# A change to a kernel

A Trainium2 kernel in raw Bass. Each change is traced through the code before it is run; then its result is given, and at the end why.

## The inputs

The reference program's inputs, by name, type and shape:

~~~text
x: float32 [64, 128, 128]
adj: float32 [64, 128, 128]
nodemask: bool [64, 128]
L0_gnn_W1: float32 [128, 128]
L0_gnn_b1: float32 [128]
L0_gnn_W2: float32 [128, 128]
L0_gnn_b2: float32 [128]
L0_gnn_eps: float32 [1]
L1_gnn_W: float32 [128, 256]
L1_gnn_b: float32 [128]
L2_gnn_weight: float32 [128, 128]
L2_gnn_bias: float32 [128]
L3_gnn_W1: float32 [256, 128]
L3_gnn_b1: float32 [128]
L3_gnn_W2: float32 [128, 128]
L3_gnn_b2: float32 [128]
L3_gnn_gamma: float32 [128]
L3_gnn_beta: float32 [128]
~~~

## The kernel

This version passes the check below. Parts that the changes do not touch are left out, as marked.

~~~python
import concourse.bass as bass
from concourse import mybir
from contextlib import ExitStack
from functools import partial
P = 128
B = 64
GROUP = 2
GROUPS = B // GROUP
SLOTS = 4
ROUNDS = GROUPS // SLOTS
PERIOD = 24.2
APART = PERIOD / SLOTS
AGES1 = 4
# ... lines 14 to 16 left out
ELL = 4
CSR = 2
SLOT_W = ELL * P
CSR_W = CSR * P
CAPACITY = CSR_W
CH = 384
TILES = CH // P
ALL_CHUNKS = -(-P * P // CH)
# ... lines 25 to 34 stand in the diff
    ALU = mybir.AluOpType
    ACT = mybir.ActivationFunctionType
    AX = mybir.AxisListType
    hh_s = nc.dram_tensor("hh_scratch", (GROUPS, P, GROUP * 2 * P), f32).ap()
    res_s = nc.dram_tensor("res_scratch", (GROUPS, P, GW), f32).ap()
    ot_s = nc.dram_tensor("ot_scratch", (GROUPS, P, GW), bf16).ap()
    ctx = ExitStack()
    with ctx:
        def sb(name, shape, dt=f32):
            return ctx.enter_context(nc.sbuf_tensor(name, shape, dt))
        def sem(name):
            return ctx.enter_context(nc.semaphore(name))
        front = sb("front", [P, FRONT_W])
        back = sb("back", [P, BACK_W])
        C = {n: front[:, i * P:(i + 1) * P] for i, n in enumerate(FRONT)}
# ... lines 50 to 55 stand in the diff
        minus = sb("minus", [P, GROUP])
        l2w = sb("l2w", [P, P])
        l2b = sb("l2b", [P, P])
        tri = sb("tri", [P, P], bf16)
        diff = sb("diff", [P, P], bf16)
        ones_b = sb("ones_b", [P, P], bf16)
        zeros = sb("zeros", [P, P])
        tq = sb("tq", [P, P], bf16)
        edge_i = sb("edge_i", [P, CH], i32)
        edge = sb("edge", [P, CH])
        edge1 = sb("edge1", [P, CH])
        edge7 = sb("edge7", [P, CSR_W])
        ident3 = sb("ident3", [P, ELL - 1, P], f32r)
        odd = sb("odd", [P, ELL - 1, P], bf16)
        place = sb("place", [P, ELL])
        listed_i = sb("listed_i", [P, CSR], i32)
        listed = sb("listed", [P, CSR])
        scaled_id = sb("scaled_id", [P, P])
        eps_col = sb("eps_col", [P, 1])
        mask8 = sb("mask8", [P, B], u8)
        mask = sb("mask", [P, B])
        diag = sb("diag", [P, B])
        seeds = sb("seeds", [P, 12])
        w2mean = sb("w2mean", [P, 1])
        w2c = sb("w2c", [P, P])
# ... lines 81 to 87 stand in the diff
        K4, K2 = range(SLOTS), range(2)
        def slots(name, width=P, dt=f32):
            return [sb(f"{name}{k}", [P, GROUP, width], dt) for k in K4]
        X, AT = slots("X"), slots("AT")
        A = slots("A")
# ... lines 93 to 98 left out
        t = [slots(f"t{l}_") for l in range(3)]
        xn = [slots(f"x{l + 1}_") for l in range(3)]
# ... lines 101 to 118 left out
        flaw = sb("flaw", [P, B + GROUPS], bf16)
# ... lines 120 to 135 left out
        S = [sb(f"S{q}", [P, GROUP, CSR_W], f32r) for q in K2]
        T = [sb(f"T{q}", [P, GROUP, CSR_W], f32r) for q in K2]
# ... lines 138 to 196 left out
        aS_ps = bank[4][:, 0:CH]
        aY_ps = bank[5][:, 0:CH].rearrange("p (t f) -> p t f", t=TILES)
        aO_ps = bank[7][:, 0:P]
        aoff_ps = bank[6][:, 0:B]
        def first_tiles(buf):
            return buf[:, 0:CH].rearrange("p (t f) -> p t f", t=TILES)
        def run(ap):
            return ap.rearrange("p a f -> p (a f)")
        aS, aT, abegun = run(S[0][:, :, :])[:, 0:CH], run(T[0][:, :, :])[:, 0:CH], run(begun[0][:, :, :])[:, 0:CH]
        aHu, aHl, apos = gHu[0][:, 0, :], gHl[0][:, 0, :], Qp[0][:, 0, :]
        aST, asq = ST[0][:, 0:TILES, :], sqE[0][:, 0:TILES, :]
        aWS, ayn, ahT = ym[0][:, 0, 0:TILES, :], yC[0][:, 0:TILES, :], hE[0][:, 0:CH]
        assum, aesd, aerstd = ssum[0][:, 0:TILES], esd[0][:, 0:TILES], erstd[0][:, 0:TILES]
# ... lines 210 to 215 stand in the diff
        s_diag = sem("diag_loaded")
        s_setp = sem("pool_setup_done")
        s_diff = sem("diagonal_of_diff")
        s_ident = sem("identities_placed")
        s_v = sem("vector_setup_steps")
        s_scaled = sem("scaled_identity_ready")
        s_bias = sem("biases_split")
        s_tables = sem("edge_tables_ready")
        s_center = sem("layer2_centered")
        x_loaded = [sem(f"x_loaded{k}") for k in K4]
        a_loaded = [sem(f"a_loaded{k}") for k in K4]
        at_loaded = [sem(f"at_loaded{k}") for k in K4]
# ... lines 228 to 235 left out
        s = {n: sem(n) for n in names}
        stored = [sem(f"group_stored{k}") for k in K4]
        ot_stored = [sem(f"ot_stored{k}") for k in K4]
        cnt_ready = sem("cnt_ready")
        count_psum = sem("count_psum")
        most_done = sem("most_done")
        off_ready = sem("off_ready")
        most_ready = sem("most_ready")
        got_loaded = [sem(f"got_loaded{q}") for q in K2]
        gh_loaded = [sem(f"gh_loaded{q}") for q in K2]
        gres_loaded = [sem(f"gres_loaded{q}") for q in K2]
# ... lines 247 to 251 left out
        b = {n: sem("u_" + n) for n in names3}
        out_stored = [sem(f"out_stored{q}") for q in K2]
# ... lines 254 to 259 left out
        a["stored"] = sem("graph_stored")
        def after(engine, name, n):
            engine.wait_ge(a[name], UNITS + n)
        SLOT_STORED = ROUNDS * 2 * 16 + 1
        def staggered(stages, r, counts, ages):
            times = [(at + APART * k, i, k) for i, (at, _) in enumerate(stages) for k in K4]
            for at, i, k in sorted((at % PERIOD, i, k) for at, i, k in times):
                age = int((stages[i][0] + APART * k) // PERIOD)
                assert age < AGES1
                if age in ages:
                    stages[i][1](k, r - age, counts[age][k])
        def count(r):
# ... lines 272 to 284 stand in the diff
                    for n in counts[age]:
                        engine.wait_ge(x_loaded[0], n)
                staggered(stages, r, counts, range(AGES1))
        def wait_past(engine, semaphore, n):
            if not isinstance(n, int) or n > 0:
                engine.wait_ge(semaphore, n)
        T3 = {"idx": 0, "T": 2.44, "spu": 3.82, "hs": 6.51, "beg": 7.08, "Qp": 7.27, "rows": 8.02, "spl": 8.21, "kS": 11.23, "V": 11.89,
              "g0": 12.34, "T2": 14.04, "r0": 14.78, "cols": 15.16, "gc": 15.34, "kST": 15.55, "g1": 15.81, "rc": 16.63, "r1": 17.9,
# ... lines 293 to 305 left out
        def passage(dense, edges, once=()):
            plan = [(at, 0, i, 0, stage) for i, (at, stage) in enumerate(once)]
# ... lines 308 to 312 left out
            for i, (at, stage) in enumerate(edges):
                for q in K2:
                    for p in range(AGES):
                        if p + int((at + PERIOD3 / 2 * q) // PERIOD3) < AGES:
                            u = 2 * p + q
                            then = PERIOD3 / 2 * u + at
# ... lines 319 to 321 left out
        def units(engine, stages, counted=()):
# ... lines 323 to 325 left out
            with engine.Fori(AGES, last) as p:
                counts = {d: engine.snap(2 * p + 1 + d) for d in range(-2 * AGES, 2)}
                for d in counted:
                    engine.wait_ge(s["a0_ready"], counts[d])
                flow(stages, p, counts.get, range(AGES))
            for late in range(AGES):
                flow(stages, last + late, constant(last + late), range(late, AGES))
        def every_graph(engine, body):
            with engine.Fori(0, GROUPS) as p:
                for h in K2:
                    body(p, h, p * 2 + h)
# ... lines 337 to 348 stand in the diff
                    load(X[k][:, :, :], x_d, SLOTS * (r + 1) + k, x_loaded[k])
            def next_at(k, r, n):
                if not is_last(r):
                    sp.wait_ge(s["sums_psum"], n)
                    sp.wait_ge(s["ai_done"], n)
                    sp.wait_ge(s["ot_ready"], n)
                    sp.wait_ge(s["unlike_done"], n)
                    load(AT[k][:, :, :], at_d, SLOTS * (r + 1) + k, at_loaded[k])
            def next_a(k, r, n):
                if not is_last(r):
                    sp.wait_ge(s["xT_psum"], n)
                    load(A[k][:, :, :], a_d, SLOTS * (r + 1) + k, a_loaded[k])
            def keep(buf, dst, ready, kept):
                def stage(k, r, n):
                    sp.wait_ge(s_const, 16)
                    sp.wait_ge(s[ready], n)
                    sp.dma_start(dst[bass.ds(SLOTS * r + k, 1), :, :].rearrange("o p c -> p (o c)"),
                                 run(buf[k][:, :, :])).then_inc(kept[k], 16)
                return stage
            def load_ot(u, q):
                sp.dma_start(run(gOT[q][:, :, :]), ot_s[bass.ds(u, 1), :, :].rearrange("o p c -> p (o c)")).then_inc(got_loaded[q], 16)
            def load_h(u, q):
                sp.dma_start(run(gH[q][:, :, :]), hh_s[bass.ds(u, 1), :, :].rearrange("o p c -> p (o c)")).then_inc(gh_loaded[q], 16)
            def load_res(u, q):
                sp.dma_start(run(gRES[q][:, :, :]), res_s[bass.ds(u, 1), :, :].rearrange("o p c -> p (o c)")).then_inc(gres_loaded[q], 16)
            def first_units():
                for q in K2:
                    sp.wait_ge(ot_stored[q], 17)
                    load_ot(q, q)
                for q in K2:
                    sp.wait_ge(stored[q], 33)
# ... lines 380 to 394 left out
            def store(q, u, count):
                sp.wait_ge(b["out_ready"], count())
                sp.dma_start(out_d[bass.ds(u * GROUP, GROUP), :, :].rearrange("g p f -> p g f"), y4[q][:, :, :]).then_inc(out_stored[q], 16)
            dense_stages = [(24.2, next_a), (25.28, next_x), (25.66, next_at), (26.27, keep(ot, ot_s, "ot_ready", ot_stored)),
# ... lines 399 to 403 left out
            for k in K4:
                sp.wait_ge(stored[k], SLOT_STORED)
                sp.wait_ge(ot_stored[k], ROUNDS * 16 + 1)
            sp.wait_ge(most_ready, 1)
            fullest = sp.value_load(most_i[0:1, 0:1], min_val=0, max_val=P * P)
            with sp.If(fullest > CAPACITY):
                for q in K2:
                    sp.wait_ge(out_stored[q], UNITS // 2 * 16 + 1)
                def load_adj(g):
                    sp.dma_start(aA[:, :], a_g[bass.ds(g, 1), :, :].rearrange("o p c -> p (o c)")).then_inc(a["A_loaded"], 16)
# ... lines 414 to 417 left out
                after(sp, "counted", B)
                def graph(p, h, g):
                    load_adj(g)
                    sp.dma_start(gH[0][:, h, :], hh_s[bass.ds(p, 1), :, h * 2 * P:(h + 1) * 2 * P].rearrange("o p c -> p (o c)")).then_inc(a["in_loaded"], 16)
                    sp.dma_start(aAT[:, :], at_g[bass.ds(g, 1), :, :].rearrange("o p c -> p (o c)")).then_inc(a["in_loaded"], 16)
                    sp.dma_start(gRES[0][:, h, :], res_s[bass.ds(p, 1), :, h * P:(h + 1) * P].rearrange("o p c -> p (o c)")).then_inc(a["res_loaded"], 16)
                    after(sp, "out_ready", g + 1)
                    sp.dma_start(out_d[bass.ds(g, 1), :, :].rearrange("o p c -> p (o c)"), ay4).then_inc(a["stored"], 16)
                every_graph(sp, graph)
                sp.wait_ge(a["stored"], 16 * B + 1)
            for q in K2:
# ... lines 429 to 469 stand in the diff
                nc.gpsimd.tensor_tensor(A0[k][:, :, :], A[k][:, :, :], spread_rows(scaled_id[:, :]), ALU.add).then_inc(s["a0_ready"], 1)
            def add_identity(k, r, n):
                pool.wait_ge(at_loaded[k], 16 * r + 16)
                wait_past(pool, s["gT_psum"], n - SLOTS)
                nc.gpsimd.tensor_tensor(AD[k][:, :, :], AT[k][:, :, :], spread_rows(ident[:, :]), ALU.add).then_inc(s["ai_done"], 1)
            def scale_adj(k, r, n):
                pool.wait_ge(s["ai_done"], n)
                pool.wait_ge(s["dis_ready"], n)
                nc.gpsimd.tensor_tensor(AD[k][:, :, :], AD[k][:, :, :], spread_cols(dis[:, k, :]), ALU.mult).then_inc(s["ad_ready"], 1)
            def mark_edges(k, r, n):
                pool.wait_ge(at_loaded[k], 16 * r + 16)
                pool.wait_ge(ot_stored[k], 16 * r + 1)
                nc.gpsimd.tensor_tensor(ot[k][:, :, :], AT[k][:, :, :], spread_rows(ident[:, :]), ALU.subtract).then_inc(s["ot_ready"], 1)
            def find_holes(k, r, n):
                pool.wait_ge(s_setp, 3)
                pool.wait_ge(s["sums_ready"], n)
                nc.gpsimd.tensor_scalar(hole[:, k, :], deg[:, k, :], -1.0, None, ALU.is_equal).then_inc(s["hole_found"], 1)
            def keep_counts(k, r, n):
                pool.wait_ge(s["hole_found"], n)
                nc.gpsimd.tensor_tensor(found[:, bass.ds(SLOTS * r + k, 1), :].rearrange("p o c -> p (o c)"), deg[:, k, :], hole[:, k, :], ALU.add).then_inc(s["found_ready"], 1)
            def guard_root(k, r, n):
                pool.wait_ge(s["dis0_done"], n)
                wait_past(pool, s["t2_done"], n - SLOTS)
                nc.gpsimd.tensor_tensor(dis[:, k, :], dis0[:, k, :], hole[:, k, :], ALU.subtract).then_inc(s["dis_ready"], 1)
            def negate_mean(k, r, n):
                pool.wait_ge(s["var1"], n)
                wait_past(pool, s["shift1"], n - SLOTS)
                nc.gpsimd.tensor_tensor(mean1[k][:, :], mv[1][k][:, :, 0], minus[:, :], ALU.mult).then_inc(s["mean1"], 1)
            def make_shift(k, r, n):
                pool.wait_ge(s["mean1"], n)
                pool.wait_ge(s["rstd1"], n)
                wait_past(pool, s["x2_ready"], n - SLOTS)
                nc.gpsimd.tensor_tensor(shift1[k][:, :], mean1[k][:, :], rstd[1][k][:, :], ALU.mult).then_inc(s["shift1"], 1)
            def add_bias2(k, r, n):
# ... lines 504 to 506 left out
                wait_past(pool, s["t2_done"], n - SLOTS)
                nc.gpsimd.tensor_tensor(xb[k][:, :, :], xn[1][k][:, :, :], spread_rows(l2b[:, :]), ALU.add).then_inc(s["xb_ready"], 1)
# ... lines 509 to 520 left out
            def add_ends(q, u, count):
                pool.wait_ge(gh_loaded[q], (u - q) * 8 + 16)
                wait_past(pool, b["HE1_psum"], count(2))
                nc.gpsimd.tensor_tensor(hs[q][:, :, :], gH[q][:, :, 0:P], gH[q][:, :, P:2 * P], ALU.add).then_inc(b["hs_ready"], 1)
            def add_halves(q, u, count):
                pool.wait_ge(b["ymE0_ready"], count())
                pool.wait_ge(b["ymE1_ready"], count())
                nc.gpsimd.tensor_tensor(half[:, :, :, :], ym[q][:, :, 0:2, :], ym[q][:, :, 2:4, :], ALU.add).then_inc(b["half_done"], 1)
            def add_pairs(q, u, count):
                pool.wait_ge(b["half_done"], count())
                wait_past(pool, b["tot_ready"], count(2))
                nc.gpsimd.tensor_tensor(accE[q][:, :, :], half[:, :, 0, :], half[:, :, 1, :], ALU.add).then_inc(b["accE_ready"], 1)
            def times_gamma(q, u, count):
                pool.wait_ge(b["tot_ready"], count())
                nc.gpsimd.tensor_tensor(tot[q][:, :, :], tot[q][:, :, :], spread_rows(C["gamma"]), ALU.mult).then_inc(b["gout_done"], 1)
            def add_residual(q, u, count):
# ... lines 537 to 539 left out
                nc.gpsimd.tensor_tensor(tout[q][:, :, :], tot[q][:, :, :], gRES[q][:, :, :], ALU.add).then_inc(b["tout_ready"], 1)
            def weights(q, u, count):
# ... lines 542 to 547 left out
                nc.gpsimd.tensor_tensor(wE[q][:, :], erstd[q][:, :], fits[:, bass.ds(u, 1), :].rearrange("p o d -> p (o d)"), ALU.mult).then_inc(b["wE_ready"], 1)
            def out_mean(q, u, count):
                pool.wait_ge(b["omv_ready"], count())
                wait_past(pool, b["oshift_ready"], count(2))
                nc.gpsimd.tensor_tensor(omean[q][:, :], omv[q][:, :, 0], minus[:, :], ALU.mult).then_inc(b["omean_ready"], 1)
            def out_shift(q, u, count):
                pool.wait_ge(b["omean_ready"], count())
                pool.wait_ge(b["orstd_done"], count())
                wait_past(pool, b["out_ready"], count(2))
                nc.gpsimd.tensor_tensor(oshift[q][:, :], omean[q][:, :], orstd[q][:, :], ALU.mult).then_inc(b["oshift_ready"], 1)
            dense_stages = [(3.9, add_scaled), (20.34, add_identity), (20.37, mark_edges), (26.78, find_holes), (28.51, keep_counts), (33.57, negate_mean),
# ... lines 559 to 565 stand in the diff
            fullest = pool.value_load(most_i[0:1, 0:1], min_val=0, max_val=P * P)
            with pool.If(fullest > CAPACITY):
                def graph(p, h, g):
                    after(pool, "in_loaded", 32 * g + 32)
                    nc.gpsimd.tensor_tensor(halves(aHu), halves(gH[0][:, h, :]), spread_rows(zeros[:, :]), ALU.add).then_inc(a["split_up"], 1)
                    after(pool, "split_up", g + 1)
                    nc.gpsimd.tensor_tensor(aHl, gH[0][:, h, :], aHu.bitcast(f32), ALU.subtract).then_inc(a["split_done"], 1)
                    nc.gpsimd.tensor_tensor(aATs[:, 0, :], aAT[:, :], zeros[:, :], ALU.add).then_inc(a["at_high"], 1)
# ... lines 574 to 576 left out
                    nc.gpsimd.tensor_tensor(aATs[:, 1, :], rest[:, :], zeros[:, :], ALU.add).then_inc(a["at_middle"], 1)
                    after(pool, "at_middle", g + 1)
                    nc.gpsimd.tensor_tensor(aATs[:, 2, :], rest[:, :], aATs[:, 1, :], ALU.subtract).then_inc(a["at_split"], 1)
                    after(pool, "O_ready", g + 1)
                    nc.gpsimd.tensor_tensor(agout, aosb, C["gamma"], ALU.mult).then_inc(a["gamma_done"], 1)
                    after(pool, "gamma_done", g + 1)
                    after(pool, "res_loaded", 16 * g + 16)
                    nc.gpsimd.tensor_tensor(atout, agout, gRES[0][:, h, :], ALU.add).then_inc(a["t_done"], 1)
# ... lines 585 to 594 stand in the diff
            act.wait_ge(s_setp, 2)
            def ln_std(layer):
                def stage(k, r, n):
                    act.wait_ge(s[f"var{layer}"], n)
                    nc.scalar.activation(std[layer][k][:, :], mv[layer][k][:, :, 1], ACT.Sqrt, bias=eps_col[:, 0:1]).then_inc(s[f"std{layer}"], 1)
                return stage
            def evict(src, dst, wait, done, func=ACT.Copy, **kw):
                def stage(k, r, n):
                    act.wait_ge(s[wait], n)
                    nc.scalar.activation(dst[k][:, :, :], src, func, **kw).then_inc(s[done], 1)
                return stage
            def root_rowsum(k, r, n):
                act.wait_ge(s["found_ready"], n)
                wait_past(act, s["dis0_done"], n - SLOTS)
                nc.scalar.activation(rsq[:, k, :], found[:, bass.ds(SLOTS * r + k, 1), :].rearrange("p o c -> p (o c)"), ACT.Sqrt, bias=ones_f[:, 0:1]).then_inc(s["rsq_ready"], 1)
            def keep_sums(k, r, n):
                wait_past(act, s["res_ready"], n - SLOTS)
                wait_past(act, s["found_ready"], n - SLOTS)
                wait_past(act, s["rdeg_ready"], n - SLOTS)
# ... lines 614 to 626 left out
            def keep_hh(k, r, n):
                act.wait_ge(stored[k], 32 * r + 1)
                act.wait_ge(s["hh_psum"], n)
                nc.scalar.activation(hh[k][:, :, :], hh_ps, ACT.Copy).then_inc(s["hh_ready"], 1)
            def store_ot(k, r, n):
                act.wait_ge(s["ot_ready"], n)
                act.dma_start(ot_s[bass.ds(SLOTS * r + k, 1), :, :].rearrange("o p c -> p (o c)"), run(ot[k][:, :, :])).then_inc(ot_stored[k], 16)
            def identities():
# ... lines 635 to 662 left out
            def hidden_ell(g):
                def stage(q, u, count):
                    act.wait_ge(b[f"HE{g}_psum"], count())
                    wait_past(act, b[f"YE{g}_psum"], count(1))
                    nc.scalar.activation(hE[g][:, :], HE_ps, ACT.Relu, bias=C["L3_b1"]).then_inc(b[f"hE{g}_ready"], 1)
                return stage
            def hidden_csr(q, u, count):
                act.wait_ge(b["HC_psum"], count())
                wait_past(act, b["YC_psum"], count(1))
                nc.scalar.activation(hC[:, :], run(HC_ps), ACT.Relu, bias=C["L3_b1"]).then_inc(b["hC_ready"], 1)
            def square_ell(g):
                def stage(q, u, count):
# ... lines 675 to 682 left out
            def spread(q, u, count):
# ... lines 684 to 687 left out
                nc.scalar.activation(esd[q][:, :], ssum[q][:, :], ACT.Sqrt, bias=eps_col[:, 0:1], scale=invp).then_inc(b["esd_ready"], 1)
            def out_std(q, u, count):
                act.wait_ge(b["omv_ready"], count())
                wait_past(act, b["orstd_done"], count(2))
                nc.scalar.activation(ostd[q][:, :], omv[q][:, :, 1], ACT.Sqrt, bias=eps_col[:, 0:1]).then_inc(b["ostd_ready"], 1)
            def apply_out(q, u, count):
                act.wait_ge(b["oshift_ready"], count())
                act.wait_ge(out_stored[q], (u - q) * 8 + 1)
                for g in K2:
                    last = nc.scalar.activation(y4[q][:, g, :], tout[q][:, g, :], ACT.Identity, bias=oshift[q][:, g:g + 1],
                                                scale=orstd[q][:, g:g + 1])
                last.then_inc(b["out_ready"], 1)
            dense_stages = [(6.13, keep_hT), (9.59, relu_u), (18.14, ln_std(0)), (22.88, keep_xT), (25.51, keep_sums), (26.81, keep_p), (29.16, root_rowsum),
                     (32.43, ln_std(1)), (34.71, apply1), (37.63, keep_gT), (44.5, ln_std(2)), (46.32, apply2), (51.26, keep_x3T),
                     (54.46, keep_hh)]
# ... lines 703 to 709 stand in the diff
            fullest = act.value_load(most_i[0:1, 0:1], min_val=0, max_val=P * P)
            with act.If(fullest > CAPACITY):
                def graph(p, h, g):
                    with act.Fori(0, ALL_CHUNKS) as c:
                        n = g * ALL_CHUNKS + c + 1
# ... lines 715 to 719 left out
                        nc.scalar.activation(ahT, aH_ps, ACT.Relu, bias=C["L3_b1"]).then_inc(a["hT_ready"], 1)
# ... lines 721 to 723 left out
                        nc.scalar.activation(aesd, assum, ACT.Sqrt, bias=eps_col[:, 0:1], scale=invp).then_inc(a["sd_ready"], 1)
# ... lines 725 to 729 left out
                    nc.scalar.activation(ostd[0][:, 0:1], omv[0][:, 0, 1:2], ACT.Sqrt, bias=eps_col[:, 0:1]).then_inc(a["ostd_ready"], 1)
                every_graph(act, graph)
        @block.vector
        def _(dve):
            step = [0]
            def then(ins):
# ... lines 736 to 765 stand in the diff
                nc.vector.tensor_scalar(b2mean[:, :], b2mean[:, :], invp, None, ALU.mult)
                then(nc.vector.tensor_scalar(w2mean[:, :], w2mean[:, :], invp, None, ALU.mult))
                nc.vector.tensor_scalar(row_out, row, b2mean[:, 0:1], None, ALU.subtract)
                then(nc.vector.tensor_scalar(matrix_out, matrix, w2mean[:, 0:1], None, ALU.subtract))
            def center_layer2():
                center(C["L2_b"], C["L2_W"], l2b[:, :], l2w[:, :])
                nc.vector.memset(seeds[:, 11:12], 0.0).then_inc(s_center, 1)
# ... lines 773 to 785 stand in the diff
                    for g in range(GROUP):
                        last = nc.vector.bn_stats(stats[layer][k][:, g, :], t[layer][k][:, g, :])
                    last.then_inc(s[f"stats{layer}"], 1)
                def ln_var(k, r, n):
                    dve.wait_ge(s_const, 16)
# ... lines 791 to 804 left out
            def find_flaws(k, r, n):
                dve.wait_ge(at_loaded[k], 16 * r + 16)
                wait_past(dve, s["unlike_done"], n - 2)
                nc.vector.scalar_tensor_tensor(run(unlike[k % 2][:, :, :]), flat(AT[k]), 1.0, flat(AT[k]), ALU.is_equal, ALU.not_equal,
                                               accum_out=flawed[:, bass.ds(SLOTS * r + k, 1)]).then_inc(s["unlike_done"], 1)
            def sum0(k, r, n):
                dve.wait_ge(x_loaded[k], 16 * r + 16)
# ... lines 812 to 816 left out
            def degrees(k, r, n):
                dve.wait_ge(s["sums_ready"], n)
                wait_past(dve, s["z_done"], n - SLOTS)
# ... lines 820 to 843 left out
            stats1, var1, rstd1, _ = layer_norm(1)
            stats2, var2, rstd2, _ = layer_norm(2)
# ... lines 846 to 886 left out
            def sums_ell(g):
                def stage(q, u, count):
# ... lines 889 to 900 left out
            def weigh_ell(g):
                def stage(q, u, count):
                    dve.wait_ge(b["wE_ready"], count())
                    wait_past(dve, b["half_done"], count(2))
                    nc.vector.tensor_tensor(ym[q][:, g, :, :], YE_ps[g], spread_last(wE[q][:, g * ELL:(g + 1) * ELL]), ALU.mult).then_inc(b[f"ymE{g}_ready"], 1)
                return stage
            def weigh_csr(q, u, count):
                dve.wait_ge(b["wE_ready"], count())
                wait_past(dve, b["O_psum"], count(2))
                nc.vector.tensor_tensor(yC[q][:, :, :], YC_ps, spread_last(wE[q][:, 2 * ELL:ROWS3]), ALU.mult).then_inc(b["yC_ready"], 1)
            def total(q, u, count):
# ... lines 912 to 914 left out
                nc.vector.tensor_tensor(tot[q][:, :, :], O_ps, accE[q][:, :, :], ALU.add).then_inc(b["tot_ready"], 1)
# ... lines 916 to 920 left out
            def out_var(q, u, count):
                dve.wait_ge(s_const, 16)
# ... lines 923 to 931 left out
                nc.vector.reciprocal(orstd[q][:, :], ostd[q][:, :]).then_inc(b["orstd_done"], 1)
            dense_stages = [(5.48, find_flaws), (14.94, sum0), (15.62, stats0), (16.57, var0), (19.4, rstd0), (20.43, apply0), (26.49, degrees), (27.21, sum1a),
                     (28.48, sum1b), (30.57, stats1), (31.6, inverse_root), (31.93, var1), (32.89, rstd1), (39.51, sum2),
                     (41.27, stats2), (42.85, var2), (44.78, rstd2)]
# ... lines 936 to 942 stand in the diff
            fullest = dve.value_load(most_i[0:1, 0:1], min_val=0, max_val=P * P)
            with dve.If(fullest > CAPACITY):
                nc.vector.tensor_scalar(edge1[:, :], edge[:, :], 1.0, None, ALU.add)
                def mark(n):
                    after(dve, "A_loaded", 16 * n)
                    nc.vector.tensor_scalar(nz[:, :], aA[:, :], 0.0, None, ALU.not_equal).then_inc(a["nz_done"], 1)
                    after(dve, "nz_done", n)
                with dve.Fori(0, B) as g:
                    mark(g + 1)
                    nc.vector.tensor_reduce(cntf[:, bass.ds(g, 1)], nz[:, :], AX.X, ALU.add).then_inc(a["counted"], 1)
                after(dve, "counted", B)
# ... lines 954 to 957 left out
                def graph(p, h, g):
# ... lines 959 to 961 left out
                    nc.vector.tensor_tensor_scan(rank[:, :], nz[:, :], zeros[:, :], 0.0, ALU.add, ALU.add).then_inc(a["rank_done"], 1)
                    after(dve, "rank_done", g + 1)
                    nc.vector.scalar_tensor_tensor(pos32[:, :], rank[:, :], goff[:, 0:1], nz[:, :], ALU.add, ALU.mult).then_inc(a["shifted"], 1)
                    with dve.Fori(0, ALL_CHUNKS) as c:
# ... lines 966 to 968 left out
                        nc.vector.tensor_scalar(abegun, edge[:, :], goff[:, 0:1], None, ALU.is_ge).then_inc(a["begun_ready"], 1)
# ... lines 970 to 975 left out
                        nc.vector.tensor_tensor(aWS, aM_ps, aST, ALU.mult).then_inc(a["WS_ready"], 1)
                        after(dve, "sq_ready", n)
                        nc.vector.tensor_reduce(assum, asq, AX.X, ALU.add).then_inc(a["ssum_ready"], 1)
# ... lines 979 to 982 left out
                        nc.vector.tensor_scalar(goff[:, :], goff[:, :], float(CH), None, ALU.subtract).then_inc(a["shifted"], 1)
                        after(dve, "O_psum", n)
                        nc.vector.tensor_tensor(acc[:, :], acc[:, :], aO_ps, ALU.add).then_inc(a["acc_done"], 1)
# ... lines 986 to 989 left out
                    dve.wait_ge(s_const, 16)
# ... lines 991 to 993 left out
                    nc.vector.reciprocal(orstd[0][:, 0:1], ostd[0][:, 0:1]).then_inc(a["orstd_done"], 1)
                    after(dve, "orstd_done", g + 1)
                    dve.wait_ge(a["stored"], 16 * g + 1)
                    nc.vector.tensor_scalar(ay4, atout, omv[0][:, 0, 0:1], orstd[0][:, 0:1], ALU.subtract, ALU.mult).then_inc(a["out_ready"], 1)
# ... lines 998 to 1005 stand in the diff
                for g in range(GROUP):
                    last = nc.tensor.matmul(out[:, g, :], lhs(g), rhs(g), start=bias is None,
                                            stop=bias is None or g == GROUP - 1)
                last.then_inc(s[done], 1)
            l3_w = back[:, P * BACK.index("L3_W1a"):P * (BACK.index("L3_W1a") + 2)]
            def hidden0(k, r, n):
                pe.wait_ge(s["a0_ready"], n)
                pe.wait_ge(x_loaded[k], 16 * r + 16)
# ... lines 1014 to 1019 stand in the diff
                wait_past(pe, s["sums_ready"], n - 1)
                pe.wait_ge(at_loaded[k], 16 * r + 16)
                for g in range(GROUP):
                    last = nc.tensor.matmul(sums_ps[:, g, :], AT[k][:, g, :], beta1[:, :], start=True, stop=True)
                last.then_inc(s["sums_psum"], 1)
            def mlp0b(k, r, n):
                if isinstance(r, int) and r == 0:
# ... lines 1027 to 1029 left out
                products(y_ps, lambda g: rT[k][:, g, :], lambda g: C["L0_W2"], "y_psum", bias=bias0)
# ... lines 1031 to 1037 left out
            def project1(k, r, n):
                if isinstance(r, int) and r == 0:
                    pe.wait_ge(s_const, 16)
# ... lines 1041 to 1100 left out
            def gather_ell(g):
                def stage(q, u, count):
# ... lines 1103 to 1135 left out
            def mlp_ell(g):
                def stage(q, u, count):
# ... lines 1138 to 1161 left out
            dense_stages = [(5.87, hidden0), (7.19, mlp0a), (12.19, mlp0b), (21.57, count_row), (22.18, turn1), (24.73, project1), (36.61, aggregate2),
# ... lines 1163 to 1210 left out
def kernel(x, adj, nodemask, L0_gnn_W1, L0_gnn_b1, L0_gnn_W2, L0_gnn_b2, L0_gnn_eps, L1_gnn_W, L1_gnn_b,
           L2_gnn_weight, L2_gnn_bias, L3_gnn_W1, L3_gnn_b1, L3_gnn_W2, L3_gnn_b2, L3_gnn_gamma, L3_gnn_beta):
    import numpy as np
    import concourse.bacc as bacc
    from concourse.bass_utils import run_bass_kernel_spmd
    x, adj = np.asarray(x), np.asarray(adj)
    def grouped(a):
        return np.ascontiguousarray(a.reshape(GROUPS, GROUP, P, P).transpose(0, 2, 1, 3).reshape(GROUPS, P, GW))
    adj_t = np.ascontiguousarray(adj.transpose(0, 2, 1))
    w1 = np.asarray(L1_gnn_W)
    w3 = np.asarray(L3_gnn_W1)
    def rows(*vectors):
# ... lines 1223 to 1243 stand in the diff
~~~

## The check

Each version is built for the chip and then run in the instruction-level simulator with its race detector on. The run must end, and the outputs must be finite and agree with the reference within bounds. A version can fail by a data race, a semaphore race, a deadlock, NaN or inf, wrong values, a read of memory that it has not written, or a refusal by the build. The simulator fills memory that was never written with NaN and refuses most reads of bytes that still belong to an earlier tile.

## Change 1, to the kernel above

~~~diff
--- before.py
+++ after.py
@@ -25,10 +25,10 @@
 LN_EPS = 1e-5
 FRONT = ["L0_W1", "L0_W2", "L0_b2"]
 BACK = ["L1_WaT", "L1_WbT", "L2_W", "L3_W1a", "L3_W1b", "L3_W2", "L1_b", "L2_b", "L3_b2", "gamma", "beta"]
-COLS = ["L0_b1", "L0_eps", "L3_b1"]
+COLS = ["L0_b1", "L3_b1"]
 FRONT_W = len(FRONT) * P + len(COLS)
 BACK_W = len(BACK) * P
-def gnn_stack(nc, x_d, a_d, at_d, mask_d, diag_d, front_d, back_d, a_g, at_g, out_d):
+def gnn_stack(nc, x_d, a_d, at_d, mask_d, diag_d, front_d, back_d, eps_d, a_g, at_g, out_d):
     f32, bf16, f16 = mybir.dt.float32, mybir.dt.bfloat16, mybir.dt.float16
     i32, u8 = mybir.dt.int32, mybir.dt.uint8
     f32r = mybir.dt.float32r
@@ -50,6 +50,7 @@
         C.update({n: back[:, i * P:(i + 1) * P] for i, n in enumerate(BACK)})
         for i, n in enumerate(COLS):
             C[n] = front[:, len(FRONT) * P + i:len(FRONT) * P + i + 1]
+        eps0 = sb("eps0", [P, 1])
         ident = sb("ident", [P, P])
         ones_f = sb("ones_f", [P, 1])
         beta1 = sb("beta1", [P, P + 1])
@@ -81,7 +82,7 @@
         b2mean = sb("b2mean", [P, 1])
         b2c = sb("b2c", [P, P])
         split = [sb(f"split{n}", [P, P]) for n in range(4)]
-        part = [sb(f"part{n}", [P, P], bf16) for n in range(9)]
+        part = [sb(f"part{n}", [P, P], bf16) for n in range(6)]
         bias0 = sb("bias0", [P, GROUP, P], bf16)
         bias1 = sb("bias1", [P, GROUP, P], bf16)
         bias3 = sb("bias3", [P, ELL, P], bf16)
@@ -210,6 +211,8 @@
         aosb, agout, atout, ay4 = accE[0][:, 0, :], tot[0][:, 0, :], tout[0][:, 0, :], y4[0][:, 0, :]
         aA, aAT, rest, nz = (hC[:, i * P:(i + 1) * P] for i in range(4))
         rank, pos32, acc, goff = sqC[:, 0, :], sqC[:, 1, :], sqC[:, 2, :], orstd[1][:, 0:1]
+        s_eps = sem("epsilon_loaded")
+        s_fill = sem("vector_fills_done")
         s_front = sem("first_constants_loaded")
         s_const = sem("const_loaded")
         s_mask = sem("mask_loaded")
@@ -272,13 +275,16 @@
             return [SLOTS * r + k + 1 for k in K4]
         def is_last(r):
             return isinstance(r, int) and r == ROUNDS - 1
-        def rounds(engine, stages, between={}, counted=()):
+        def rounds(engine, stages, once=(), counted=()):
             def all_counts(r):
                 return [count(r - age) for age in range(AGES1)]
-            for r in range(AGES1):
-                staggered(stages, r, all_counts(r), range(r + 1))
-                if r in between:
-                    between[r]()
+            plan = [(at, 0, i, 0, stage) for i, (at, stage) in enumerate(once)]
+            for i, (at, stage) in enumerate(stages):
+                for k in K4:
+                    for r in range(AGES1 - int((at + APART * k) // PERIOD)):
+                        plan.append((PERIOD * r + at + APART * k, 1, i, k, partial(stage, k, r, SLOTS * r + k + 1)))
+            for _, _, _, _, call in sorted(plan, key=lambda x: x[:4]):
+                call()
             with engine.Fori(AGES1, ROUNDS - 1) as r:
                 counts = [[engine.snap(n) for n in ns] for ns in all_counts(r)]
                 for age in counted:
@@ -337,12 +343,16 @@
         block = ctx.enter_context(nc.Block())
         @block.sync
         def _(sp):
-            sp.dma_start(front[:, :], front_d).then_inc(s_front, 16)
             def load(dst, src, group, sm):
                 sp.dma_start(dst.rearrange("p g f -> p (g f)"), src[bass.ds(group, 1), :, :].rearrange("o p c -> p (o c)")).then_inc(sm, 16)
-            for k in K4:
-                load(A[k][:, :, :], a_d, k, a_loaded[k])
-                load(X[k][:, :, :], x_d, k, x_loaded[k])
+            load(A[0][:, :, :], a_d, 0, a_loaded[0])
+            sp.dma_start(front[:, :], front_d).then_inc(s_front, 16)
+            load(A[1][:, :, :], a_d, 1, a_loaded[1])
+            sp.dma_start(back[:, :], back_d).then_inc(s_const, 16)
+            load(AT[0][:, :, :], at_d, 0, at_loaded[0])
+            load(A[2][:, :, :], a_d, 2, a_loaded[2])
+            load(A[3][:, :, :], a_d, 3, a_loaded[3])
+            load(AT[3][:, :, :], at_d, 3, at_loaded[3])
             def next_x(k, r, n):
                 if not is_last(r):
                     sp.wait_ge(s["t0_done"], n)
@@ -429,41 +439,30 @@
                 sp.wait_ge(out_stored[q], UNITS // 2 * 16 + 1)
         @block.gpsimd
         def _(pool):
-            nc.gpsimd.memset(zeros[:, :], 0.0)
-            nc.gpsimd.memset(ident[:, :], 0.0)
-            nc.gpsimd.memset(ones_b[:, :], 1.0)
+            nc.gpsimd.memset(eps_col[:, :], LN_EPS)
+            nc.gpsimd.memset(ones_f[:, :], 1.0)
+            nc.gpsimd.memset(minus[:, :], -1.0)
             nc.gpsimd.memset(tri[:, :], 1.0)
-            nc.gpsimd.memset(eps_col[:, :], LN_EPS)
-            nc.gpsimd.memset(bias0[:, :, :], 0.0)
-            nc.gpsimd.memset(bias1[:, :, :], 0.0)
-            nc.gpsimd.memset(bias3[:, :, :], 0.0)
-            nc.gpsimd.memset(ones_f[:, :], 1.0)
-            nc.gpsimd.memset(beta1[:, P:P + 1], 1.0)
-            nc.gpsimd.memset(minus[:, :], -1.0)
-            for i in range(ELL - 1):
-                nc.gpsimd.memset(odd[:, i, :], 2.0 * i + 1.0)
-            for i in range(ELL):
-                nc.gpsimd.memset(place[:, i:i + 1], float(i))
-            nc.gpsimd.memset(diff[:, :], 0.0).then_inc(s_setp, 1)
+            nc.gpsimd.memset(diff[:, :], 0.0)
+            nc.gpsimd.memset(ident[:, :], 0.0).then_inc(s_setp, 1)
             pool.wait_ge(s_setp, 1)
             nc.gpsimd.affine_select(out=ident[:, :], in_=ident[:, :], compare_op=ALU.not_equal, fill=1.0,
                                     base=0, pattern=[[-1, P]], channel_multiplier=1).then_inc(s_setp, 1)
+            nc.gpsimd.iota(edge_i[:, :], pattern=[[1, CH]], base=0, channel_multiplier=0)
+            nc.gpsimd.iota(listed_i[:, :], pattern=[[P, CSR]], base=0, channel_multiplier=1)
+            nc.gpsimd.affine_select(out=tri[:, :], in_=tri[:, :], compare_op=ALU.is_ge, fill=0.0,
+                                    base=-1, pattern=[[1, P]], channel_multiplier=-1)
+            nc.gpsimd.affine_select(out=diff[:, :], in_=diff[:, :], compare_op=ALU.not_equal, fill=1.0,
+                                    base=0, pattern=[[-1, P]], channel_multiplier=1).then_inc(s_diff, 1)
+            pool.wait_ge(s_diff, 1)
+            nc.gpsimd.affine_select(out=diff[:, :], in_=diff[:, :], compare_op=ALU.not_equal, fill=-1.0,
+                                    base=-1, pattern=[[-1, P]], channel_multiplier=1).then_inc(s_setp, 1)
             def spread_rows(row):
                 return row.unsqueeze(1).to_broadcast([P, GROUP, P])
             def spread_cols(ap):
                 return ap.unsqueeze(2).to_broadcast([P, GROUP, P])
             def halves(ap):
                 return ap.rearrange("p (a f) -> p a f", f=P)
-            def index_constants():
-                nc.gpsimd.iota(edge_i[:, :], pattern=[[1, CH]], base=0, channel_multiplier=0)
-                nc.gpsimd.iota(listed_i[:, :], pattern=[[P, CSR]], base=0, channel_multiplier=1)
-                nc.gpsimd.affine_select(out=tri[:, :], in_=tri[:, :], compare_op=ALU.is_ge, fill=0.0,
-                                        base=-1, pattern=[[1, P]], channel_multiplier=-1)
-                nc.gpsimd.affine_select(out=diff[:, :], in_=diff[:, :], compare_op=ALU.not_equal, fill=1.0,
-                                        base=0, pattern=[[-1, P]], channel_multiplier=1).then_inc(s_diff, 1)
-                pool.wait_ge(s_diff, 1)
-                nc.gpsimd.affine_select(out=diff[:, :], in_=diff[:, :], compare_op=ALU.not_equal, fill=-1.0,
-                                        base=-1, pattern=[[-1, P]], channel_multiplier=1).then_inc(s_setp, 1)
             pool.wait_ge(s_scaled, 1)
             def add_scaled(k, r, n):
                 pool.wait_ge(a_loaded[k], 16 * r + 16)
@@ -559,7 +558,7 @@
                      (34.21, make_shift), (34.26, guard_root), (35.9, scale_adj), (37.09, add_bias2), (48.2, residual)]
             edge_stages = [(T3["spl"], split_lower), (T3["hs"], add_ends), (T3["a1"], add_halves), (T3["a2"], add_pairs), (T3["gm"], times_gamma),
                       (T3["rs"], add_residual), (T3["w"], weights), (T3["om"], out_mean), (T3["sh"], out_shift)]
-            rounds(pool, dense_stages, between={0: index_constants}, counted=(1,))
+            rounds(pool, dense_stages, counted=(1,))
             passage(dense_stages, edge_stages)
             units(pool, edge_stages, counted=(0, 1))
             pool.wait_ge(most_ready, 1)
@@ -585,10 +584,16 @@
                 every_graph(pool, graph)
         @block.scalar
         def _(act):
-            act.dma_start(back[:, :], back_d).then_inc(s_const, 16)
+            def load(dst, src, group, sm):
+                act.dma_start(run(dst[:, :, :]), src[group:group + 1, :, :].rearrange("o p c -> p (o c)")).then_inc(sm, 16)
+            act.dma_start(eps0[:, :], eps_d).then_inc(s_eps, 16)
+            load(X[0], x_d, 0, x_loaded[0])
+            load(X[1], x_d, 1, x_loaded[1])
             act.dma_start(mask8[:, :], mask_d).then_inc(s_mask, 16)
-            for k in K4:
-                act.dma_start(run(AT[k][:, :, :]), at_d[k:k + 1, :, :].rearrange("o p c -> p (o c)")).then_inc(at_loaded[k], 16)
+            load(AT[1], at_d, 1, at_loaded[1])
+            load(X[2], x_d, 2, x_loaded[2])
+            load(AT[2], at_d, 2, at_loaded[2])
+            load(X[3], x_d, 3, x_loaded[3])
             act.dma_start(diag[:, :], diag_d).then_inc(s_diag, 16)
             nc.scalar.preload_act_table(ACT.Sqrt)
             act.wait_ge(s_front, 16)
@@ -703,7 +708,7 @@
             edge_stages = [(T3["spu"], split_upper), (T3["Qp"], keep_Q), (T3["kS"], keep_S), (T3["kST"], keep_ST), (T3["r0"], hidden_ell(0)),
                       (T3["r1"], hidden_ell(1)), (T3["rc"], hidden_csr), (T3["s0"], square_ell(0)), (T3["s1"], square_ell(1)),
                       (T3["sqc"], square_csr), (T3["std"], spread), (T3["fstd"], out_std), (T3["app"], apply_out)]
-            rounds(act, dense_stages, between={0: identities})
+            rounds(act, dense_stages, once=[(PERIOD, identities)])
             passage(dense_stages, edge_stages)
             units(act, edge_stages)
             act.wait_ge(most_ready, 1)
@@ -736,30 +741,44 @@
                 ins.then_inc(s_v, 1)
                 step[0] += 1
                 dve.wait_ge(s_v, step[0])
+            nc.vector.memset(bias0[:, :, :], 0.0)
+            nc.vector.memset(ones_b[:, :], 1.0)
+            nc.vector.memset(bias1[:, :, :], 0.0)
+            nc.vector.memset(bias3[:, :, :], 0.0)
+            nc.vector.memset(zeros[:, :], 0.0)
+            nc.vector.memset(beta1[:, P:P + 1], 1.0)
+            for i in range(ELL - 1):
+                nc.vector.memset(odd[:, i, :], 2.0 * i + 1.0)
+            for i in range(ELL):
+                nc.vector.memset(place[:, i:i + 1], float(i))
+            for i, counter in enumerate(stored + ot_stored + out_stored + [a["stored"]]):
+                nc.vector.memset(seeds[:, i:i + 1], 0.0).then_inc(counter, 1)
+            nc.vector.memset(flaw[:, :], 0.0).then_inc(s_fill, 1)
+            dve.wait_ge(s_fill, 1)
             dve.wait_ge(s_setp, 2)
-            dve.wait_ge(s_front, 16)
-            then(nc.vector.tensor_scalar(w2mean[:, :], C["L0_eps"], 1.0, None, ALU.add))
+            dve.wait_ge(s_eps, 16)
+            then(nc.vector.tensor_scalar(w2mean[:, :], eps0[:, :], 1.0, None, ALU.add))
             nc.vector.tensor_scalar(scaled_id[:, :], ident[:, :], w2mean[:, 0:1], None, ALU.mult).then_inc(s_scaled, 1)
             def split_bias(row, bias, copies, m):
+                def keep(r, ap):
+                    return nc.vector.tensor_copy(bias[32 * r:32 * r + 1, :, :], ap[32 * r:32 * r + 1, :].unsqueeze(1).to_broadcast([1, copies, P]))
+                keep(0, row)
                 then(nc.vector.tensor_copy(part[m][:, :], row))
                 then(nc.vector.tensor_tensor(split[0][:, :], row, part[m][:, :], ALU.subtract))
+                keep(1, split[0])
                 then(nc.vector.tensor_copy(part[m + 1][:, :], split[0][:, :]))
                 then(nc.vector.tensor_tensor(split[1][:, :], split[0][:, :], part[m + 1][:, :], ALU.subtract))
-                then(nc.vector.tensor_copy(part[m + 2][:, :], split[1][:, :]))
-                for r in range(3):
-                    last = nc.vector.tensor_copy(bias[32 * r:32 * r + 1, :, :], part[m + r][32 * r:32 * r + 1, :].unsqueeze(1).to_broadcast([1, copies, P]))
+                last = keep(2, split[1])
                 last.then_inc(s_bias, 1)
-            split_bias(C["L0_b2"], bias0, GROUP, 0)
-            for i, counter in enumerate(stored + ot_stored + out_stored + [a["stored"]]):
-                nc.vector.memset(seeds[:, i:i + 1], 0.0).then_inc(counter, 1)
             def edge_tables():
                 dve.wait_ge(s_setp, 3)
-                dve.wait_ge(s_diag, 16)
                 nc.vector.tensor_copy(listed[:, :], listed_i[:, :])
                 then(nc.vector.tensor_copy(edge[:, :], edge_i[:, :]))
                 nc.vector.tensor_scalar(edge7[:, :], edge[:, 0:CSR_W], 2.0, 2.0 * ELL - 1.0, ALU.mult, ALU.add)
-                nc.vector.scalar_tensor_tensor(tq[:, :], tri[:, :], 2.0, ident[:, :], ALU.mult, ALU.add)
-                nc.vector.tensor_scalar(flaw[:, 0:B], diag[:, :], 1.0, None, ALU.not_equal).then_inc(s_tables, 1)
+                nc.vector.scalar_tensor_tensor(tq[:, :], tri[:, :], 2.0, ident[:, :], ALU.mult, ALU.add).then_inc(s_tables, 1)
+            def diagonal_flaws():
+                dve.wait_ge(s_diag, 16)
+                nc.vector.tensor_scalar(flaw[:, 0:B], diag[:, :], 1.0, None, ALU.not_equal)
             def center(row, matrix, row_out, matrix_out):
                 nc.vector.tensor_reduce(b2mean[:, :], row, AX.X, ALU.add)
                 then(nc.vector.tensor_reduce(w2mean[:, :], matrix, AX.X, ALU.add))
@@ -773,13 +792,16 @@
             def center_layer3():
                 center(C["L3_b2"], C["L3_W2"], b2c[:, :], w2c[:, :])
             def split_layer3():
-                split_bias(b2c[:, :], bias3, ELL, 3)
-            dve.wait_ge(s_const, 16)
+                split_bias(b2c[:, :], bias3, ELL, 4)
+            def split_layer1():
+                split_bias(C["L1_b"], bias1, GROUP, 2)
+            edge_tables()
+            dve.wait_ge(s_front, 16)
+            split_bias(C["L0_b2"], bias0, GROUP, 0)
             dve.wait_ge(s_mask, 16)
             nc.vector.tensor_copy(mask[:, :], mask8[:, :])
+            dve.wait_ge(s_const, 16)
             nc.vector.tensor_copy(beta1[:, 0:P], C["beta"])
-            split_bias(C["L1_b"], bias1, GROUP, 6)
-            center_layer2()
             def layer_norm(layer):
                 def ln_stats(k, r, n):
                     dve.wait_ge(s[f"t{layer}_done"], n)
@@ -936,7 +958,7 @@
             edge_stages = [(T3["beg"], begin), (T3["T"], slot_edges), (T3["T2"], list_edges), (T3["d0"], sums_ell(0)), (T3["d1"], sums_ell(1)), (T3["dc"], sums_csr),
                       (T3["rec"], invert), (T3["x0"], weigh_ell(0)), (T3["x1"], weigh_ell(1)), (T3["yn"], weigh_csr),
                       (T3["tot"], total), (T3["st"], out_stats), (T3["ag"], out_var), (T3["frec"], out_rstd)]
-            rounds(dve, dense_stages, between={1: center_layer3, 2: split_layer3, 3: edge_tables}, counted=(1, 2, 3))
+            rounds(dve, dense_stages, once=[(21, split_layer1), (22, center_layer2), (26, center_layer3), (26.1, diagonal_flaws), (72, split_layer3)], counted=(1, 2, 3))
             passage(dense_stages, edge_stages, once=[(COUNTED, cast_counts), (COUNTED + 1.2, fullest_graph)])
             units(dve, edge_stages, counted=range(-8, 1))
             dve.wait_ge(most_ready, 1)
@@ -998,8 +1020,8 @@
                 every_graph(dve, graph)
         @block.tensor
         def _(pe):
-            pe.wait_ge(s_front, 16)
             pe.wait_ge(s_setp, 2)
+            pe.wait_ge(s_fill, 1)
             def products(out, lhs, rhs, done, bias=None):
                 if bias is not None:
                     nc.tensor.matmul(out, ones_b[:, :], bias[:, :, :], start=True, stop=False)
@@ -1014,6 +1036,8 @@
                 wait_past(pe, s["rT_ready"], n - 1)
                 products(hT_ps, lambda g: X[k][:, g, :], lambda g: A0[k][:, g, :], "hT_psum")
             def mlp0a(k, r, n):
+                if isinstance(r, int) and r == 0:
+                    pe.wait_ge(s_front, 16)
                 pe.wait_ge(s["hT_ready"], n)
                 nc.tensor.matmul(u_flat, C["L0_W1"], flat(hT0[k]), start=True, stop=True).then_inc(s["u_psum"], 1)
             def count_row(k, r, n):
@@ -1223,21 +1247,21 @@
         return [np.broadcast_to(np.asarray(v).reshape(1, P), (P, P)) for v in vectors]
     def side_by_side(parts):
         return np.ascontiguousarray(np.concatenate([np.asarray(m) for m in parts], axis=1))
-    cols = [np.asarray(L0_gnn_b1).reshape(P, 1), np.broadcast_to(np.asarray(L0_gnn_eps).reshape(1, 1), (P, 1)),
-            np.asarray(L3_gnn_b1).reshape(P, 1)]
+    cols = [np.asarray(L0_gnn_b1).reshape(P, 1), np.asarray(L3_gnn_b1).reshape(P, 1)]
     first = side_by_side([L0_gnn_W1, L0_gnn_W2] + rows(L0_gnn_b2) + cols)
     consts = side_by_side([w1[:, :P].T, w1[:, P:].T, L2_gnn_weight, w3[:P], w3[P:], L3_gnn_W2]
                           + rows(L1_gnn_b, L2_gnn_bias, L3_gnn_b2, L3_gnn_gamma, L3_gnn_beta))
     arrays = {
         "x_groups": grouped(x), "adj_groups": grouped(adj), "adjT_groups": grouped(adj_t),
         "diagonal": np.ascontiguousarray(np.diagonal(adj, axis1=1, axis2=2).T),
-        "nodemask_T": np.ascontiguousarray(np.asarray(nodemask).T).view(np.uint8), "first_constants": first, "constants": consts,
+        "nodemask_T": np.ascontiguousarray(np.asarray(nodemask).T).view(np.uint8), "first_constants": first, "epsilon": np.ascontiguousarray(np.broadcast_to(np.asarray(L0_gnn_eps).reshape(1, 1), (P, 1))),
+        "constants": consts,
         "adj": np.ascontiguousarray(adj), "adj_T": adj_t,
     }
     nc = bacc.Bacc("TRN2", target_bir_lowering=False, num_devices=1)
     ap = {n: nc.dram_tensor(n, a.shape, mybir.dt.from_np(a.dtype), kind="ExternalInput").ap() for n, a in arrays.items()}
     out = nc.dram_tensor("out", (B, P, P), mybir.dt.float32, kind="ExternalOutput").ap()
-    gnn_stack(nc, ap["x_groups"], ap["adj_groups"], ap["adjT_groups"], ap["nodemask_T"], ap["diagonal"], ap["first_constants"], ap["constants"],
+    gnn_stack(nc, ap["x_groups"], ap["adj_groups"], ap["adjT_groups"], ap["nodemask_T"], ap["diagonal"], ap["first_constants"], ap["constants"], ap["epsilon"],
               ap["adj"], ap["adj_T"], out)
     r = run_bass_kernel_spmd(nc, [arrays], core_ids=[0])
     return r.results[0]["out"]
~~~

### Trace

1. The hunks in order.
 - `COLS` loses `"L0_eps"`; `gnn_stack` gains `eps_d`.
 - New `eps0` [P,1]. `part` shrinks from 9 tiles to 6.
 - New semaphores `s_eps` and `s_fill`.
 - `rounds` swaps `between` for timed `once`, in one sorted plan.
 - SP and ACT split the first loads differently; `back` moves to SP and X to ACT.
 - Pool keeps six fills and runs the index constants up front.
 - ACT `identities` become `once` at PERIOD.
 - DVE takes over the fills of `bias0/1/3`, `ones_b`, `zeros`, `beta1[:, P:P + 1]`, `odd`, `place`, and adds a `flaw` fill. `split_bias` is rewritten. `edge_tables` loses the diagonal part and runs early. Layer-1 split and layer-2 centering move into `once`.
 - PE waits `s_fill` at the start, and `s_front` only in `mlp0a`.
 - The host packs the epsilon separately.

2. Operands and shapes. `FRONT_W` = 3*128 + 2 = 386. The host's `first` joins W1, W2, one broadcast row and two columns, also 386. `gnn_stack` expects `front_d, back_d, eps_d, a_g, at_g, out_d`; the call passes first_constants, constants, epsilon, adj, adj_T, out, which matches. The only printed reader of `C["L0_eps"]` is replaced by `eps0`. `partial` is imported. SBUF drops by three 256-byte tiles per partition and gains one small column.

3. First loads. A: SP loads 0, 1, 2, 3. X: ACT loads 0, 1, 2, 3. AT: SP loads 0 and 3, ACT loads 1 and 2. All twelve occur once, each adding 16 to its own slot's semaphore. Can SP's later `next_x` write X while ACT's load is unfinished, or mix increments? It waits `s["t0_done"], n`; the layer-0 result needs `hidden0`, which waits `x_loaded[k], 16 * r + 16`. `next_at` waits `ai_done`, whose producer waits `at_loaded[k]`, and `next_a` waits `xT_psum`. No order between the two queues is needed.

4. Pool setup. `ident` is now the last fill and carries `s_setp` 1; the wait on it precedes the affine selects of `ident`, `tri` and `diff`, whose fills are earlier on the same engine. Does a cross-core hazard arise? The Trainium skill states that a Pool core may begin the next instruction while others still finish; these selects read the same partitions they write, and the second `diff` select waits `s_diff`. `s_setp` takes 1, 2, 3, with 3 after the iotas, `tri` and both `diff` steps. All this precedes `pool.wait_ge(s_scaled, 1)`, while DVE raises `s_scaled` needing only `s_setp` 2 and `s_eps`. There is no cycle.

5. Fills moved to DVE: who reads them elsewhere?
 - PE (`ones_b`, biases, `beta1` last column): `pe.wait_ge(s_fill, 1)`, raised by the last fill on a FIFO engine.
 - Pool (`zeros`): `s_scaled` comes from DVE after `dve.wait_ge(s_fill, 1)`.
 - DVE itself: the same `s_fill` wait, which matters because the skill says the drain alone does not make a same-engine read safe.
 - ACT: `eps_col` and `ones_f` remain with Pool and are covered by `s_setp` 2. Should hidden `identities` read `place`, ACT has by 24.2 passed `ln_std(0)` (18.14), waiting on DVE's `var0`.

6. `split_bias`. `keep(0, row)` writes partition 0 of a filled bias. `split[0]` is finished through `then` before `keep(1, split[0])` reads partition 32, and `split[1]` likewise before `keep(2, ...)` at partition 64. The casts equal those of the former `part` copies, so the values are unchanged. Source and destination start in the same quadrant. `m` = 0, 2, 4 uses part indices 0 to 5, within six. `keep(2)` carries `s_bias`; earlier keeps precede it in order. Reuse of `split[0]` by the next call follows several `then` waits.

7. `s_bias` numbering. The order is bias0 (before rounds), layer 1 (21), layer 3 (72): values 1, 2, 3, as formerly. Might PE need value 2 before DVE can give it? `mlp0b` runs at 12.19 with `bias0`; layer 1's `project1` is at 24.73. DVE reaches 21 after `sum0` 14.94 and `apply0` 20.43, which need layer-0 work only. The exact waits lie in left-out lines; the printed use of `bias0` in `mlp0b` calls for 1 only.

8. The plan in `rounds`. For slot k and stage at `at`, age = int((at + 6.05k)//24.2), and r runs over 0..3-age. For `next_a`, k=0: age 1, r = 0, 1, 2 at times 24.2, 48.4, 72.6. The old code called it in blocks 1, 2, 3 with r - age = 0, 1, 2: the same set. For `add_scaled`, k=3: 22.05, age 0, r = 0..3, last at 94.65. Count `SLOTS * r + k + 1` equals `count(r)[k]`. The key is `x[:4]`, which leaves the partial out, so partials are never compared. The loop then starts at r = 4 unchanged.

9. Moved constants. `center_layer2` at 22 comes after the `s_const` wait and raises `s_center`; its layer-2 addition is at 37.09. `center_layer3` at 26 precedes `split_layer3` at 72; the last `then` in `center` covers `b2c`. `w2mean` is read by `scaled_id` long before `center` overwrites it, with `then` waits between.

10. Removed `s_tables` cover for `flaw`. `diagonal_flaws` writes `flaw[:, 0:B]` with no increment. Does a later reader see it? It is on DVE at 26.1, while `cast_counts` is also DVE, in the passage, and `split_layer3` at 72 performs several waited steps after it. Any later DVE increment covers it in order; the consumer's lines are left out. The fill of `flaw` was waited for.

11. `s_front` deferred on PE. Before `mlp0a` k=0 (7.19) only `hidden0` k=0 (5.87) runs, reading X and A0. `mlp0b` with `L0_W2` follows `mlp0a`. `count_row` (21.57) reads `beta1`; its copy still precedes DVE's rounds, and hence `sum0` at 14.94. PE's `mlp0b` for k=1 (18.24) reuses `y_ps`, though its wait is among the left-out lines. The copy's place before `sum0` is unchanged by the edit.

12. Weighing. No printed access lost its order. The riskiest new cross-engine reads are Pool's of `zeros`, closed by `s_scaled` after `s_fill`, and PE's of `beta1`'s last column and the biases, closed by `s_fill` and `s_bias`. Residual doubt rests on hidden waits for `flaw` and `bias1`. The forecast is a pass.

Verdict before the run: it passes the check (chance of passing: 86 in 100).

### Result

The version failed with a data race.

~~~text
RaceCondition: Single-core race (core 0)
READ(mask) without proper synchronization with prior op WRITE(mask) which is DVE instruction #39, but this READ is only synchronized with DVE instructions through #38.
Prior Instruction I-3871 : DVE TensorCopy wait:S[mask_loaded]>=16 out=[dt.float32@mask_set:[[64, 128], [1, 64]]] in=[dt.uint8@mask8_set:[[64, 128], [1, 64]]] 
Current Instruction I-3880 : DVE TensorScalarPtr wait:S[y_psum]>=1 out=[dt.float32@t0_0_set:[[256, 128], [1, 128]]] in=[dt.float32@bank1_set:[[512, 128], [1, 128]], dt.float32@mask_set:[[64, 128], [1, 1]], dt.float32@X0_set:[[256, 128], [1, 128]]] op0=AluOpType.mult reverse0=False op1=AluOpType.add reverse1=False apply_transpose=False is_tensor_scalar_addr=False is_scalar_tensor_tensor=True is_tensor_tensor_scan=False negate_second_output=False 
~~~

## Trying a fix

The message says that a DVE `TensorScalarPtr`, I-3880, which waits only for `y_psum` >= 1, reads `mask` while DVE is known complete only through #38. The write, I-3871, is DVE #39: `nc.vector.tensor_copy(mask[:, :], mask8[:, :])`. With bank1 and X0 as its other inputs, the reader is likely `sum0` for slot 0. The copy carries no increment, and neither does the `beta1` copy behind it; `rounds` follows at once. Before the change, `split_bias(C["L1_b"], bias1, GROUP, 6)` and `center_layer2()` stood there, and their `then` waits covered both copies. Moving those calls into `once` at 21 and 22 removed that cover before `sum0` at 14.94. A repair needs a completion wait between the copies and `rounds`. Wrapping the later `beta1` copy in `then` covers both with one wait. `diagonal_flaws` also lacks an increment, but the `then` waits of `split_layer3` follow it.

~~~diff
--- before.py
+++ after.py
@@ -802,5 +802,5 @@
             nc.vector.tensor_copy(mask[:, :], mask8[:, :])
             dve.wait_ge(s_const, 16)
-            nc.vector.tensor_copy(beta1[:, 0:P], C["beta"])
+            then(nc.vector.tensor_copy(beta1[:, 0:P], C["beta"]))
             def layer_norm(layer):
                 def ln_stats(k, r, n):
~~~

The `beta1` copy raises `s_v` after the `mask` copy on the in-order engine, and DVE waits for that count before any stage of `rounds`, so #39 is covered. `step` counts the extra increment, so later `then` waits keep matching. No other engine is printed waiting on `s_v`, and the wait needs only work already issued, so no cycle arises. The remaining risk is a second race behind this one, around the moved `bias1`, `flaw` or `place`, whose consumers stand in left-out lines. Chance of passing: 85 in 100.

The patched version passed the check.

The run confirms that this race is gone and that none stood behind it on the paths that it executed. The patched version was not run on a chip. The patch cures the fault and keeps the whole change. The body of `sum0` is left out, so that it is the reader rests on the operands in the message and on the times of the stages. "A repair needs a completion wait between the copies and `rounds`" is too narrow: one between the `mask` copy and its first reader is enough.

## Why change 1 failed

The rule behind the message: a DVE read needs a wait or an explicit drain that covers the earlier DVE write, and queue order alone is neither. Before the change the `then` waits inside the two moved setup calls supplied that cover.

On a chip (not run) harm is unlikely. The Trainium skill says one intervening DVE op removed the stale read in its measurements, and here the `beta1` copy and `find_flaws` stand between. It also says AWS's compiler wants a semaphore, so the checker is stricter than the measurement.

The trace in hindsight. No step visited `mask`. Step 1 named what moved out of the hunk around its copy but not the copy that stayed, and step 11 looked only at its neighbour: "its copy still precedes DVE's rounds, and hence `sum0`". That concerns `beta1`, which PE reads, so a later DVE increment can cover it. `mask` is read by DVE itself, the case for which step 5 had cited the skill that the drain alone is not enough.

Steps 7 and 9 followed the moved `split_layer1` and `center_layer2` for their own data, never listing the `then` waits that left with them. Listing what DVE does from the mask copy to 14.94 would have shown the gap: a `beta1` copy, then `find_flaws` at 5.48 and 11.53, with no printed wait on a DVE increment later than the mask copy.

Step 12's "No printed access lost its order" was therefore false: the write of `mask` is printed, and it lost its order before a read that stands in left-out lines. Step 4's "needing only `s_setp` 2 and `s_eps`" omits `s_fill`, which adds no cycle. The unsignalled `flaw` write that step 10 asked about is not touched by the repair, and the patched version passed.

To carry over. When setup blocks are moved later on a Vector queue, list the self-waits inside them and find every earlier unsignalled write they covered, then check its first same-engine reader for another semaphore path.
